# A change to a kernel

A Trainium2 kernel in raw Bass. Each change is traced through the code before it is run; then its result is given, and at the end why.

## The inputs

From the reference program:

~~~python
kernel_name = 'mk_adaln_d2_jaxref_r4_15f364'
~~~

The reference program's inputs, by name, type and shape:

~~~text
L0_attn_x: float32 [2, 1024, 512]
L0_attn_Wk: float32 [64, 512]
L0_attn_Wv: float32 [64, 512]
L0_attn_Wq: float32 [64, 512]
L0_attn_Wa_w: float32 [64, 512]
L0_attn_Wa_b: float32 [64]
L0_attn_lam: float32 [64]
L0_attn_norm_w: float32 [64]
L0_attn_Wo: float32 [512, 64]
L0_ffn_w_gate_up: float32 [4096, 512]
L0_ffn_w_proj: float32 [512, 2048]
L0_c: float32 [2, 512]
L0_wmod: float32 [512, 3072]
L1_attn_time_decay: float32 [512]
L1_attn_time_first: float32 [512]
L1_attn_time_mix_key: float32 [1, 1, 512]
L1_attn_time_mix_value: float32 [1, 1, 512]
L1_attn_time_mix_receptance: float32 [1, 1, 512]
L1_attn_Wk: float32 [512, 512]
L1_attn_Wv: float32 [512, 512]
L1_attn_Wr: float32 [512, 512]
L1_attn_Wo: float32 [512, 512]
L1_ffn_wq_gate: int32 [1408, 512]
L1_ffn_s_gate: float32 [1408]
L1_ffn_wq_up: int32 [1408, 512]
L1_ffn_s_up: float32 [1408]
L1_ffn_wq_down: int32 [512, 1408]
L1_ffn_s_down: float32 [512]
L1_c: float32 [2, 512]
L1_wmod: float32 [512, 3072]
~~~

## The kernel

This version passes the check below. Parts that the changes do not touch are left out, as marked.

~~~python
from contextlib import ExitStack
import math
import concourse.bass as bass
from concourse import mybir
F32 = mybir.dt.float32
BF16 = mybir.dt.bfloat16
F16 = mybir.dt.float16
I32 = mybir.dt.int32
ALU = mybir.AluOpType
ACT = mybir.ActivationFunctionType
AX = mybir.AxisListType
P = 128
B, S, D = 2, 1024, 512
KD = D // P
NS = 64
TG = 512
NJ = TG // P
NG = B * S // TG
GB = S // TG
NT = B * S // P
NC = S // P
H0 = 2048
H1 = 1408
# ... lines 24 to 33 stand in the diff
CODES = KD * 2 * H1 + M1 * D
CODE_PARTS = 32
ORDER = (0, 2, 1, 3)
SHARED = KD * (TG + 1) + 3 * KD * TG + KD * TG + 4 * KD * P + 8 * TG
PAIRS, DOWN_PAIRS = KD * H0 // D, M0 // 2
# ... lines 39 to 42 left out
WSTEPS = 7
# ... lines 44 to 46 left out
class Count:
# ... lines 48 to 54 left out
    def link(self, ins):
        self.did(ins)
        self.settle()
def at_chunk(scan, name, t):
    return scan[name][t % NC // HC][:, t // NC * HC + t % HC]
def at_group(scan, name, g):
    return scan[name][g % GB][:, g // GB * HC:(g // GB + 1) * HC]
def finish_section(nc, dve, c, keep, n, src, done, mark):
    a, j = SECTIONS[n]
    if j in KIND:
        kind = KIND[j]
        one, scale = (1.0 if kind in (1, 3) else 0.0), (HS if kind >= 2 else 1.0)
        dst = keep["modv"][:, a * 4 + kind].rearrange("p f b -> p (f b)")
        nc.vector.tensor_scalar(dst, src, one, scale, ALU.add, ALU.mult).then_inc(done, 1)
# ... lines 69 to 78 left out
    c.link(nc.vector.tensor_scalar(sgn, val, 0.0, 2.0, ALU.is_ge, ALU.mult))
    c.link(nc.vector.scalar_tensor_tensor(dst, sgn, -1.0, val, ALU.add, ALU.mult))
    c.link(nc.vector.tensor_scalar(dst, dst, 0.25, 0.5 if (a, j) == (1, 2) else 1.0, ALU.max, ALU.mult))
    ins = nc.vector.scalar_tensor_tensor(dst, sgn, -1.0, dst, ALU.add, ALU.mult)
    if (a, j) == (1, 5):
        c.link(ins)
        ins = nc.vector.tensor_tensor(dst, dst, keep["sdown"][:].unsqueeze(2).broadcast_to([P, KD, B]), ALU.mult)
    return ins
def head(nc, dram, keep, scan, sems, whole, ctx):
    def sb(name, shape, dt=F32):
        return ctx.enter_context(nc.sbuf_tensor(name, shape, dt))
    def pb(name, shape, dt=F32):
        return ctx.enter_context(nc.psum_tensor(name, shape, dt))
    def sem(name):
# ... lines 93 to 99 stand in the diff
    scan["LT"][0] = sb("LT", [P, NT // 2, 3, P])[:]
    MS = 3
# ... lines 102 to 124 left out
    state, kept, base, res, w, dw = ([scan[n][:, b] for b in range(B)] for n in ("state", "kept", "base", "res", "w", "dw"))
    err, sur = ([scan[n][:, b:b + 1] for b in range(B)] for n in ("err", "sur"))
    junk = [scan["junk"][:, b] for b in range(B)]
    okt, okp, okrow = lam[:, 0:B * HC], lam[:, NT:NT + 4], lam[0:1, NT + 4:NT + 8]
# ... lines 129 to 138 left out
    py = [pcum[:, 2 * NJ * NS - (B - b) * NS:2 * NJ * NS - (B - b - 1) * NS] for b in range(B)]
# ... lines 140 to 146 left out
    consts, act_steps, c_silu, lam_sig, dve_steps = (
        sem(n) for n in ("consts", "act_steps", "c_silu", "lam_sig", "dve_steps"))
# ... lines 149 to 160 left out
    (resid, res_out, squared, gated, w_ready, y_full, y_out, h_full, h_out, kept_ready, dw_ready, checked) = (
        [sem(f"{n}{b}") for b in range(B)] for n in (
            "resid", "res_out", "squared", "gated", "w_ready", "y_full", "y_out", "h_full", "h_out", "kept_ready",
            "dw_ready", "checked"))
# ... lines 165 to 172 stand in the diff
    def share(h, ops):
        h, n = h - TERNARY_FROM, HALVES - TERNARY_FROM
        return range(max(0, ops * h // n), max(0, min(ops, ops * (h + 1) // n)))
    def ternary_step(n):
        if n == 0:
            return 0, 0
        q, i = divmod(n - 1, WSTEPS)
        if q == PAIRS - 1:
            return q, i + 1
# ... lines 182 to 188 stand in the diff
    def _(sp):
        def load_x(u):
# ... lines 191 to 283 left out
    def _(act):
        def cast(q, i):
# ... lines 286 to 289 left out
            if i < 2:
                kind, dst, scale = ((ACT.Abs, wabs, 2.0), (ACT.Sign, wsgn, 1.0))[i]
                nc.scalar.activation(dst[:, q % 2], wraw[:, q % 2], kind, scale=scale).then_inc(w_cast, 1)
# ... lines 293 to 303 left out
        def squares(u):
# ... lines 305 to 307 left out
            nc.scalar.activation(sq[u % 2][:].rearrange("p j k d -> p j (k d)"), pp[:, :, 0:2 * NS],
                                 ACT.Square).then_inc(sq_ready, 1)
        def gate_tanh(u):
            act.wait_ge(z_ready, u + 1)
            nc.scalar.activation(z[u % 2], z[u % 2], ACT.Tanh, scale=0.5).then_inc(tanh_z, 1)
# ... lines 313 to 338 left out
        nc.scalar.activation(ctmp[:], cT[:], ACT.Tanh, scale=0.5).then_inc(act_steps, 1)
        act.wait_ge(params_in, 16 * 9)
        nc.scalar.activation(lam[:], lam[:], ACT.Exp, scale=-1.0).then_inc(act_steps, 1)
# ... lines 342 to 345 left out
        nc.scalar.activation(junk[0][:, 0, 0:1], ones[:, 0:1], ACT.Exp)
        def inputs(h):
            for u, i in stages(h):
                if 10 <= i < 10 + KD:
                    modulated(u, i - 10)
                elif i == 18:
                    squares(u)
                    gate_tanh(u)
                elif i == 20:
                    alphas(u)
                elif i == 21:
                    exponentials(u, 0)
                    exponentials(u, 1)
                elif i == 25:
                    keep_bt(u)
                if i in (25, 27, 29, 31):
                    transposed(u, (i - 25) // 2)
# ... lines 363 to 365 left out
        def kept_state(n, b):
# ... lines 367 to 369 left out
            nc.scalar.activation(kept[b], state[b][:, n % 2], ACT.Copy, scale=g1[:, b * NC + n:b * NC + n + 1]
                                 ).then_inc(kept_ready[b], 1)
        def surprise(n, r, b):
            src = base[b] if r == 0 else res[b]
            act.wait_ge(res_out[b], n * R + r + 1)
            nc.scalar.activation(junk[b][:, 0], src[:, 1], ACT.Square, accum_out=err[b]).then_inc(squared[b], 1)
            act.wait_ge(squared[b], n * R + r + 1)
            nc.scalar.activation(sur[b], err[b], ACT.Tanh, scale=0.5 / SURPRISE).then_inc(gated[b], 1)
# ... lines 378 to 386 stand in the diff
        def keep_y(n, b):
            for other in range(B):
                act.wait_ge(y_full[other], n + 1)
            nc.scalar.activation(keep["y"][:, b * NC + n], py[b], ACT.Copy).then_inc(y_out[b], 1)
        for h in range(FROM, 0):
            inputs(h)
            casts(h)
        act.wait_ge(ready, 2)
        for n in range(HC):
            for r in range(R):
                for b in range(B):
                    h = 2 * (n * R + r) + b
                    surprise(n, r, b)
                    if (r, b) == (1, 0) and n:
                        keep_y(n - 1, 0)
                        keep_y(n - 1, 1)
# ... lines 403 to 415 stand in the diff
    def _(pe):
        def section(n, part):
            a, j = SECTIONS[n]
            if part == 0:
                pe.wait_ge(wmod_in[n % MS], 16 * (n // MS + 1))
            for f in (2 * part, 2 * part + 1):
                for k in range(KD):
                    mm = nc.tensor.matmul(pcol[n][:, f * B:(f + 1) * B], wmod[:, n % MS, k, f * P:(f + 1) * P],
                                          csilu[:, a, k, :], start=(k == 0), stop=(k == KD - 1))
            if part:
                mm.then_inc(mod_ps, 1)
        def section_row(n):
            a, j = SECTIONS[n]
            pe.wait_ge(wmod_in[n % MS], 16 * (n // MS + 1))
            if n == 2:
                pe.wait_ge(kq_ready, 8)
            else:
                pe.wait_ge(mod_out, n)
            for k in range(KD):
                mm = nc.tensor.matmul(prow, csilu[:, a, k, :], wmod[:, n % MS, k, :], start=(k == 0), stop=(k == KD - 1))
            mm.then_inc(mod_row, 1)
        def section_columns(n):
            pe.wait_ge(mod_kept, n - 1)
            for f in range(KD):
                mm = nc.tensor.transpose(pcol[n][:, f * B:(f + 1) * B], wmod[0:B, n % MS, 0, f * P:(f + 1) * P], ident[0:B, 0:B])
            mm.then_inc(mod_ps, 1)
# ... lines 442 to 517 left out
        def inputs(h):
            for u, i in stages(h):
                if 10 <= i < 10 + KD:
                    feature_major(u, i - 10)
                elif 14 <= i < 14 + NJ:
                    projection(u, i - 14)
                elif i == 20:
                    cumulated(u, 0)
                    cumulated(u, 1)
                elif i in (25, 27, 29, 31):
                    transposes(u, (i - 25) // 2)
                elif i in (26, 28, 30, 32):
                    products(u, (i - 26) // 2)
# ... lines 531 to 535 left out
        def residual(n, r, b):
# ... lines 537 to 540 left out
            else:
                if r == 1:
                    pe.wait_ge(l_out, ORDER.index(t // NJ) * NJ + n % NJ + 1)
                pe.wait_ge(w_ready[b], n * R + r)
            if n or r:
                pe.wait_ge(res_out[b], n * R + r)
# ... lines 547 to 553 left out
        def states(n, b):
            pe.wait_ge(w_ready[b], n * R + R)
            if n % NJ == 0:
                pe.wait_ge(bt_kept, ORDER.index((b * NC + n) // NJ) + 1)
            if n:
                pe.wait_ge(h_out[b], n + 1)
            nc.tensor.matmul(ph[b], at_chunk(scan, "bt", b * NC + n), w[b][:, (n * R + REFINE) % 2], start=True, stop=True).then_inc(h_full[b], 1)
        def outputs(n, b):
            t = b * NC + n
# ... lines 563 to 567 left out
            nc.tensor.matmul(py[b], at_chunk(scan, "LT", t)[:, 2], w[b][:, (n * R + REFINE) % 2], start=True, stop=False)
            nc.tensor.matmul(py[b], at_chunk(scan, "kqT", t)[:, 2], state[b][:, n % 2], start=False, stop=True).then_inc(y_full[b], 1)
        for h in range(FROM, 0):
            means(h)
            inputs(h)
        pe.wait_ge(ready, 2)
        for n in range(HC):
            for r in range(R):
                for b in range(B):
                    h = 2 * (n * R + r) + b
                    residual(n, r, b)
                    means(h)
                    inputs(h)
                    if late_section(h)[1] == 0:
                        section_row(late_section(h)[0])
                    if late_section(h)[1] == 2:
                        section_columns(late_section(h)[0])
# ... lines 585 to 587 left out
                        else:
                            outputs(n - 1, 0)
                            outputs(n - 1, 1)
# ... lines 591 to 596 stand in the diff
        nc.tensor.transpose(pm[0][0:1, 0:P], okp[:, 3:4], ident[:]).then_inc(ok_t, 1)
    @block.vector
    def _(dve):
# ... lines 600 to 611 left out
        def norm_rows(u, j):
            if j == 0:
# ... lines 614 to 616 left out
                c.link(nc.vector.scalar_tensor_tensor(nmr[:], mv[:, :, 0], -1.0, rstd[:, u % 2], ALU.mult, ALU.mult))
# ... lines 618 to 646 left out
        def before(u):
            dve.wait_ge(cum_ready, u + 1)
            nc.vector.tensor_tensor(lprev[u % 2], pc, la[u % 2], ALU.subtract).then_inc(lp_ready, 1)
# ... lines 650 to 658 left out
        def tilted(u, i):
# ... lines 660 to 663 left out
            if i < 2:
                ins = nc.vector.tensor_tensor(kt[u % 2][:, :, i], chunk(scan["kq"], u)[:, :, i], upin[u % 2], ALU.mult)
            elif i == 2:
                if u >= 2:
                    dve.wait_ge(kt_full, (u - 1) * NJ)
                ins = nc.vector.tensor_tensor(qy[u % 2][:], chunk(scan["kq"], u)[:, :, 1], up[u % 2], ALU.mult)
            else:
# ... lines 671 to 673 left out
                ins = nc.vector.tensor_tensor(bt[u % 2][:], chunk(scan["kq"], u)[:, :, 0], be[u % 2], ALU.mult)
# ... lines 675 to 683 left out
        def section(n):
            dve.wait_ge(mod_ps, max(n + 1, 2))
            ins = finish_section(nc, dve, c, keep, n, pcol[n], mod_out, n + 1)
            if ins:
                ins.then_inc(row_out, 1)
        def ternary(q, i):
            if (q, i) != (0, 0):
                dve.wait_ge(w_steps, number[q, i] - 1)
            wt, scale = keep["wt"][:, 2 * q:2 * q + 2], wscale[:, q % 2]
            if i < 2:
                dve.wait_ge(mean_full, 2 * q + i + 1)
                ins = nc.vector.tensor_scalar(scale[:, i], pm[0], 1e-8, None, ALU.max, ALU.max,
                                              accum_out=wsmax[:, 2 * q + i:2 * q + i + 1])
            elif i == 2:
                ins = nc.vector.tensor_tensor(whash[:], scale, wabs[:, q % 2], ALU.is_lt)
            elif i == 3:
                dve.wait_ge(w_cast, 3 * q + 2)
                ins = nc.vector.tensor_tensor(whash[:], whash[:], wsgn[:, q % 2], ALU.mult)
            elif i == 4:
                ins = nc.vector.tensor_tensor(whash[:], whash[:], scale, ALU.mult)
            elif i == 5:
                dve.wait_ge(w_cast, 3 * q + 3)
                ins = nc.vector.tensor_tensor(whash[:], whash[:], wt, ALU.subtract)
            else:
                ins = nc.vector.tensor_tensor(wt, wt, whash[:], ALU.add)
# ... lines 709 to 728 left out
        nc.vector.tensor_scalar(cum[:], cum[:], half[:, 0:1], None, ALU.subtract).then_inc(ready, 1)
# ... lines 730 to 748 left out
        def inputs(h):
            for u, i in stages(h):
                if u and 0 <= i < NJ:
                    norm_stats(u, i)
                elif u and i == 4:
                    norm_sums(u)
                elif u and 6 <= i < 6 + NJ:
                    norm_rows(u, i - 6)
                elif i == 18:
                    gate_in(u)
                    values(u)
                elif i == 19:
                    lengths(u)
                    log_alphas(u)
                elif i == 20:
                    keys(u, 0)
                    keys(u, 1)
                elif i == 21:
                    before(u)
                    betas(u, 0)
                elif i == 22:
                    betas(u, 1)
                    if u:
                        growths(u).then_inc(ready, 1)
                    else:
                        c.did(growths(u))
                elif i in (23, 24):
                    tilted(u, 2 * (i - 23))
                    tilted(u, 2 * (i - 23) + 1)
                elif i == 25:
                    spans(u, 0)
                    spans(u, 1)
                elif i in (26, 28, 30, 32):
                    masked(u, (i - 26) // 2)
        def residual(n, r, b):
            t = b * NC + n
            dve.wait_ge(resid[b], n * R + r + 1)
            if r == 0:
                nc.vector.tensor_tensor(base[b], scan["v"][:, t:t + 1].broadcast_to([P, 2, NS]), pr[b], ALU.subtract
                                        ).then_inc(res_out[b], 1)
            else:
                nc.vector.tensor_tensor(res[b], base[b], pr[b], ALU.subtract).then_inc(res_out[b], 1)
        def weighted(n, r, b):
            src = base[b] if r == 0 else res[b]
# ... lines 793 to 802 stand in the diff
            t = b * NC + n
            dve.wait_ge(h_full[b], n + 1)
            dve.wait_ge(kept_ready[b], n + 1)
            if n:
                dve.wait_ge(y_full[b], n)
            if n >= NJ - 1:
# ... lines 809 to 818 stand in the diff
                ternary(*ternary_step(i))
        for h in range(FROM, 0):
            inputs(h)
            late(h)
        for n in range(HC):
# ... lines 824 to 835 stand in the diff
                for at in (h, h + 1):
# ... lines 837 to 858 stand in the diff
        c.link(nc.vector.tensor_reduce(okrow[:, 0:1], pm[0][0:1, 0:P], AX.X, ALU.min))
        c.link(nc.vector.tensor_copy(keep["settled"][:], okrow[:, 0:1]))
GENERAL = ("started", "rows_ready", "cols_full", "cols_ready", "beta_ready", "h_ready", "read_full", "e_ready", "err_full",
           "gate_ready", "w_ready", "diag_ready", "spread_full", "decay_ready", "y_full", "y_out", "back_full", "back_out")
def general_scan(nc, keep, scan, mem, banks, signals, ctx):
# ... lines 864 to 870 left out
    beta, h, first, e = part(NS, P), part(NS, P), part(NS, NT), part(NS, 2)
# ... lines 872 to 874 left out
    (started, rows_ready, cols_full, cols_ready, beta_ready, h_ready, read_full, e_ready, err_full, gate_ready, w_ready,
# ... lines 876 to 879 left out
    def _(dve):
        with dve.If(dve.value_load(keep["settled"][:]) == 0):
            nc.vector.memset(h[:], 0.0).then_inc(started, 1)
            for n in range(NT):
                nc.vector.memset(first[:, n:n + 1], 0.0 if n % NC == 0 else 1.0).then_inc(started, 1)
            dve.wait_ge(started, at[started] + NT + 1)
            with dve.Fori(0, NT) as n:
# ... lines 887 to 893 left out
                nc.vector.tensor_scalar(h[:], h[:], first[:, bass.ds(n, 1)], None, ALU.mult).then_inc(h_ready, 1)
                dve.wait_ge(beta_ready, at[beta_ready] + n * 2 + 1)
                nc.vector.tensor_tensor(beta[:], beta[:], cols[:, 0], ALU.mult).then_inc(beta_ready, 1)
                with dve.Fori(0, P) as t:
# ... lines 898 to 907 left out
                    nc.vector.scalar_tensor_tensor(w[:], gate[:], 1.0, e[:, 0:1], ALU.add, ALU.mult).then_inc(w_ready, 1)
                    dve.wait_ge(w_ready, at[w_ready] + s + 1)
# ... lines 910 to 920 left out
            dve.wait_ge(back_out, at[back_out] + NT)
    @block.scalar
    def _(act):
        with act.If(act.value_load(keep["settled"][:]) == 0):
            with act.Fori(0, NT) as n:
                with act.Fori(0, P) as t:
                    act.wait_ge(err_full, at[err_full] + n * P + t + 1)
                    nc.scalar.activation(gate[:], p_err[0:NS, 0:1], ACT.Tanh, scale=0.5 / SURPRISE).then_inc(gate_ready, 1)
# ... lines 929 to 954 left out
def groups(nc, dram, keep, scan, shared, sems, ctx):
    def sb(name, shape, dt=F32):
        return ctx.enter_context(nc.sbuf_tensor(name, shape, dt))
# ... lines 958 to 961 left out
    ident, ones, modv, gates, bmax = keep["ident"], keep["ones"], keep["modv"], keep["gates"], keep["bmax"]
    wdecay, first, mix = keep["wdecay"], keep["first"], keep["mix"]
# ... lines 964 to 969 left out
    ynT = hf[0:NS, 1]
    stats, mv, taken = sb("g_stats", [P, NJ, 6]), sb("g_mv", [P, NJ, 2]), sb("g_taken", [P, 1])
# ... lines 972 to 978 stand in the diff
        v = shared[:, taken_shared[0]:taken_shared[0] + n]
        taken_shared[0] += n
# ... lines 981 to 989 left out
    last, state = sb("last", [P, B, KD, 1]), sb("wkv_state", [P, B, 3, KD])
    omix, ndecay, nfirst = sb("omix", [P, 3, KD]), sb("ndecay", [P, KD]), sb("nfirst", [P, KD])
    wmod = [xs[2 + i] for i in range(2)]
    CUT = CODES // CODE_PARTS
    flat = xs[3][:].rearrange("p j d -> p (j d)")
    codes = flat[:, 0:2 * CUT].bitcast(I32).rearrange("p (s n) -> p s n", s=2)
# ... lines 996 to 1002 stand in the diff
    wdown1 = wproj.bitcast(F16)
    pg = [pb(f"g_g{i}", [P, TG]) for i in range(2)]
# ... lines 1005 to 1026 left out
    kept_ready, squared, gated_ready, w_ready, dw_ready, checked = (
        sems[f"{n}0"] for n in ("kept_ready", "squared", "gated", "w_ready", "dw_ready", "checked"))
    ROUNDS, CHUNKS, CASTS, TERNARY = HC * R, HC, 3 * PAIRS, WSTEPS * PAIRS
    WMOD_AT, WRAW_AT = (2 * 16, 2 * 16), (PAIRS // 2 * 16, PAIRS // 2 * 16)
    MT = (M0, M1)
# ... lines 1032 to 1043 stand in the diff
    STEPS = HC * (R + 1)
    SECTION, SECTION_PERIOD = 3, 6
    SETTLED_AT = 41
    def scan_step(q):
        n, odd = (q + PREFIX - 1, 0) if q < 0 else divmod(q - 1, 2)
        n += 0 if q < 0 else PREFIX - 1
        return (HC + n // (R + 1), n % (R + 1)) if 0 <= n < STEPS and not odd else None
    def round_no(n, r):
        return (n - HC) * R + r
    def section_part(q):
        n, stage = divmod(q - SECTION, SECTION_PERIOD)
        return n + EARLY_SECTIONS, stage
# ... lines 1056 to 1058 left out
    def code_parts(t):
        t -= CODES_FROM
        return range(CODE_PARTS * t // CODES_TILES, min(CODE_PARTS, CODE_PARTS * (t + 1) // CODES_TILES)) if t >= 0 else ()
# ... lines 1062 to 1087 left out
    def tensor_program(pe, tiles):
# ... lines 1089 to 1117 left out
        def scan_unit(n, r):
            w = scan["w"]
            if r < R:
                dst, full = take("res", n, r)
                if r:
                    pe.wait_ge(w_ready, ROUNDS + round_no(n, r))
# ... lines 1124 to 1137 left out
            pe.wait_ge(w_ready, ROUNDS + round_no(n, R))
# ... lines 1139 to 1154 left out
        def section(n):
            (a, j), i = SECTIONS[n], n - EARLY_SECTIONS
            dst, full = take("row", n)
            pe.wait_ge(wmod_in[i % 2], WMOD_AT[i % 2] + 16 * (i // 2 + 1))
            for k in range(KD):
                mm = nc.tensor.matmul(dst[0:B, :], keep["csilu"][:, a, k, :], wmod[i % 2][:, k, :],
                                      start=(k == 0), stop=(k == KD - 1))
            mm.then_inc(full, 1)
        def section_columns(n):
            dst, full = take("section", n)
            wait_freed(pe, "row", n)
            for f in range(KD):
                mm = nc.tensor.transpose(dst[:, f * B:(f + 1) * B], wmod[(n - EARLY_SECTIONS) % 2][0:B, 0, f * P:(f + 1) * P],
                                         ident[0:B, 0:B])
            mm.then_inc(full, 1)
# ... lines 1170 to 1216 left out
        def side(q):
            if scan_step(q):
                scan_unit(*scan_step(q))
            n, stage = section_part(q)
# ... lines 1221 to 1295 left out
    def vector_program(dve, tiles):
# ... lines 1297 to 1352 left out
        def gated(f, j):
# ... lines 1354 to 1359 left out
            if layer:
                ins = nc.vector.tensor_tensor(tmp[:, j % 2], pd[j][:], row, ALU.mult)
            else:
                root = wait_root(("sums", f))
                ins = nc.vector.scalar_tensor_tensor(tmp[:, j % 2], pd[j][:], root[:, j:j + 1], row, ALU.mult, ALU.mult)
# ... lines 1365 to 1372 left out
        def scan_evac(n, r):
            wait_full(dve, "res", n, r)
            src = bank("res", n, r)[:, 0:2 * B * NS].rearrange("p (b k d) -> p b k d", b=B, k=2)
            if r == 0:
                ins = nc.vector.tensor_tensor(scan["base"], scan_v[:, :, n:n + 1].broadcast_to([P, B, 2, NS]), src, ALU.subtract)
            else:
                ins = nc.vector.tensor_tensor(scan["res"], scan["base"], src, ALU.subtract)
            ins.then_inc(freed("res", n, r), 1)
        def weighted(n, r):
# ... lines 1382 to 1401 stand in the diff
                wait_full(dve, "y", n - 1)
            for b in range(B):
                t = b * NC + n
                ins = nc.vector.scalar_tensor_tensor(scan["state"][:, b, 1 - n % 2], bank("h", n)[0:NS, b * NS:(b + 1) * NS],
                                                     gh[:, t:t + 1], scan["kept"][:, b], ALU.mult, ALU.add)
            ins.then_inc(freed("h", n), 1)
        def scan_first(q):
            if scan_step(q):
                n, r = scan_step(q)
                if r < R:
# ... lines 1412 to 1424 stand in the diff
                nc.vector.tensor_tensor(okp[:, 3:4], okp[:, 0:1], okp[:, 2:3], ALU.mult).then_inc(ok_ready, 1)
            else:
# ... lines 1427 to 1429 left out
                c.link(nc.vector.tensor_copy(keep["settled"][:], okrow[:, 0:1]))
        def section(n):
            if n in GATE_ROWS and GATE_ROWS.index(n) >= 2:
                dve.wait_ge(row_kept, 16 * B * (GATE_ROWS.index(n) - 1))
            wait_full(dve, "section", n)
            ins = finish_section(nc, dve, c, keep, n, bank("section", n)[:, 0:KD * B], freed("section", n), use["section", n] // 2 + 1)
            if ins:
                ins.then_inc(row_out, 1)
        def ternary(p, i):
# ... lines 1439 to 1446 left out
            if i == 2:
                for half in range(2):
                    wait_freed(dve, "mean", p, half)
                ins = nc.vector.tensor_tensor(whash, wscale, wabs, ALU.is_lt)
            elif i == 3:
                dve.wait_ge(w_cast, CASTS + 3 * p + 2)
                ins = nc.vector.tensor_tensor(whash, whash, wsgn, ALU.mult)
            elif i == 4:
                ins = nc.vector.tensor_tensor(whash, whash, wscale, ALU.mult)
            elif i == 5:
                dve.wait_ge(w_cast, CASTS + 3 * p + 3)
                ins = nc.vector.tensor_tensor(whash, whash, wt, ALU.subtract)
            else:
                ins = nc.vector.tensor_tensor(wt, wt, whash, ALU.add)
# ... lines 1461 to 1482 left out
        def code_bound():
            c.settle()
            nc.vector.tensor_reduce(bmax[:, 5:6], wmax1[:], AX.X, ALU.max).then_inc(w1_max, 1)
# ... lines 1486 to 1517 left out
        def edge(i):
# ... lines 1519 to 1522 left out
            if ORDER[i] % GB:
                nc.vector.tensor_copy(hm[:, :, 0:1], last[:, b]).then_inc(edge_ready, 1)
# ... lines 1525 to 1536 left out
        def maxima(i, m):
# ... lines 1538 to 1545 left out
            nc.vector.tensor_tensor(kd[:], kd[:], run[:, 0, 0:TG], ALU.subtract).then_inc(d_ready, 1)
# ... lines 1547 to 1597 left out
        def side(q):
# ... lines 1599 to 1606 left out
            n, stage = section_part(q)
# ... lines 1608 to 1693 left out
    def scalar_program(act, tiles):
        def y_columns(i):
            wait_full(act, "yT", i)
            nc.scalar.activation(ynT, bank("yT", i)[0:NS, :], ACT.Copy, scale=keep["normw"][:]).then_inc(freed("yT", i), 1)
        def modulated(f, k):
# ... lines 1699 to 1706 left out
            nc.scalar.activation(h16[f % 2][:, 0, k], bank(key, k)[:], ACT.Identity, scale=sc, bias=bi).then_inc(h_ready, 1)
            nc.scalar.activation(hf[:, k % 2], bank(key, k)[:], ACT.Identity, scale=sc, bias=bi).then_inc(freed(key, k), 1)
        def modulated1(i, k):
# ... lines 1710 to 1713 left out
            nc.scalar.activation(hm[:, k, 1:TG + 1], bank(key, k)[:], ACT.Identity, scale=modv[:, 5, k, b:b + 1],
                                 bias=modv[:, 4, k, b:b + 1]).then_inc(freed(key, k), 1)
        def earlier(i, w, k):
# ... lines 1717 to 1722 left out
            nc.scalar.activation(xmix[:, w, k], hm[:, k, 0:TG], ACT.Copy, scale=omix[:, w, k:k + 1]).then_inc(pre_ready, 1)
# ... lines 1724 to 1729 left out
        def surprise(n, r):
            src, s = scan["res" if r else "base"], ROUNDS + round_no(n, r)
            wait_freed(act, "res", n, r)
            for b in range(B):
                ins = nc.scalar.activation(scan["junk"][:, b, 0], src[:, b, 1], ACT.Square, accum_out=err[:, b:b + 1])
            ins.then_inc(squared, 1)
            act.wait_ge(squared, s + 1)
            nc.scalar.activation(sur, err, ACT.Tanh, scale=0.5 / SURPRISE).then_inc(gated_ready, 1)
        def kept_state(n):
            if n > HC:
                wait_freed(act, "h", n - 1)
            for b in range(B):
# ... lines 1742 to 1749 stand in the diff
                ins = nc.scalar.activation(scan["junk"][:, b, 2], scan["w"][:, b, round_no(n, REFINE) % 2], ACT.Square,
                                           accum_out=size[:, t:t + 1])
            ins.then_inc(checked, 1)
# ... lines 1753 to 1755 left out
        def scan_part(q):
            if scan_step(q):
                n, r = scan_step(q)
                if r < R:
# ... lines 1760 to 1766 stand in the diff
            nc.scalar.activation(wmod[(n - EARLY_SECTIONS) % 2][0:B, 0], bank("row", n)[0:B, :], ACT.Copy
                                 ).then_inc(freed("row", n), 1)
        def cast(p, i):
# ... lines 1770 to 1773 left out
            dst, kind, scale = ((wabs, ACT.Abs, 2.0), (wsgn, ACT.Sign, 1.0),
                                (keep["wt"][:, 2 * (PAIRS + p):2 * (PAIRS + p) + 2], ACT.Copy, 1.0))[i]
            nc.scalar.activation(dst, wraw[:, p % 2], kind, scale=scale).then_inc(w_cast, 1)
# ... lines 1777 to 1780 left out
        def gate_tanh(t):
            layer, _, m, _ = place(t)
            act.wait_ge(gate_full, t + 1)
            scale = keep["sgate1"][:, m:m + 1] if layer else 0.5 / HS
            nc.scalar.activation(th[:], pg[0][:], ACT.Tanh, scale=scale).then_inc(th_ready, 1)
        def high_part(t):
# ... lines 1787 to 1791 left out
            if layer == 0:
# ... lines 1793 to 1796 left out
                nc.scalar.activation(sqh[:, m % 2], hid[:, t % 2], ACT.Square).then_inc(sq_ready, 1)
        def evacuated(i, m, w):
# ... lines 1799 to 1803 left out
            else:
                nc.scalar.activation(rt[:], bank(*key)[:], ACT.Tanh, scale=0.5).then_inc(freed(*key), 1)
        def slacks(i, m):
# ... lines 1807 to 1809 left out
            nc.scalar.activation(eb[:], kd[:], ACT.Relu, scale=-1.0, bias=wdecay[:, m:m + 1]).then_inc(relu_ready, 1)
            nc.scalar.activation(ea[:], kd[:], ACT.Relu, bias=ndecay[:, m:m + 1]).then_inc(relu_ready, 1)
            nc.scalar.activation(fa[:], kd[:], ACT.Relu, bias=first[:, m:m + 1]).then_inc(relu_ready, 1)
            nc.scalar.activation(fb[:], kd[:], ACT.Relu, scale=-1.0, bias=nfirst[:, m:m + 1]).then_inc(relu_ready, 1)
        def exponentials(i, m):
            act.wait_ge(relu_ready, (i * KD + m + 1) * 4)
            nc.scalar.activation(eb[:], eb[:], ACT.Exp, scale=-1.0)
            nc.scalar.activation(ea[:], ea[:], ACT.Exp, scale=-1.0).then_inc(e_out, 1)
            nc.scalar.activation(fa[:], fa[:], ACT.Exp, scale=-1.0)
            nc.scalar.activation(fb[:], fb[:], ACT.Exp, scale=-1.0).then_inc(f_out, 1)
# ... lines 1820 to 1827 left out
        def side(q):
            scan_part(q)
            n, stage = section_part(q)
# ... lines 1831 to 1922 left out
    def sync_program(sp, tiles):
# ... lines 1924 to 1960 left out
        def load_wmod(n):
            (a, j), i = SECTIONS[n], n - EARLY_SECTIONS
            if i >= 2:
                wait_full(sp, "section", n - 2)
# ... lines 1965 to 1974 left out
        def side(q):
# ... lines 1976 to 1978 left out
            n, stage = section_part(q)
# ... lines 1980 to 1997 left out
        for t in tiles:
# ... lines 1999 to 2006 left out
            if t == CODES_FROM + CODES_TILES:
                sp.wait_ge(steps, code_no[CODE_PARTS - 1])
                for i in range(2):
                    sp.wait_ge(codes_kept[i], 16 * CODE_PARTS // 2)
                load_x(3)
            o = t - M0 * (NG - 1)
            if o == 0:
                for s in range(2):
                    sp.wait_ge(codes_kept[s], 16 * CODE_PARTS // 2)
# ... lines 2016 to 2060 left out
_INS = ["x", "w4", "lam", "wab", "normw", "wo0", "wt", "c0", "wmod0", "decay", "first", "mix", "w1", "wo1",
        "codes", "sgate", "sup", "sdown", "c1", "wmod1"]
def build(nc, dram):
    with ExitStack() as whole:
        def sb(name, shape, dt=F32):
            return whole.enter_context(nc.sbuf_tensor(name, shape, dt))
        keep = {
# ... lines 2068 to 2070 left out
            "first": sb("first", [P, KD]), "mix": sb("mix", [P, 3, KD]), "modv": sb("modv", [P, 8, KD, B]),
            "sdown": sb("sdown", [P, KD]), "gcol": sb("gcol", [P, 4, KD * B]), "okay": sb("okay", [P, NT + 8]),
            "gates": sb("gates", [P, 4, B, D]), "y": sb("y", [P, NT, NS]), "settled": sb("settled", [1, 1], I32),
# ... lines 2074 to 2088 left out
        HT = NT // 2
        scan = {"kq": part(P, (NT, 2, NS)), "al": part(P, (NT, NS)), "v": part(P, (NT, NS)),
                "state": part(NS, (B, 2, NS)), "kept": part(NS, (B, NS)), "base": part(P, (B, 2, NS)),
                "res": part(P, (B, 2, NS)), "w": part(P, (B, 2, NS)), "dw": part(P, (B, NS)),
# ... lines 2093 to 2099 stand in the diff
        keep["wraw"], keep["wabs"], keep["wsgn"] = part(P, (2, 2, D)), part(P, (2, D), BF16), part(P, (2, D), BF16)
        keep["wscale"], keep["whash"] = part(P, (2, D), BF16), part(P, (2, D), BF16)
        dram["rows"] = nc.dram_tensor("gate_rows", (len(GATE_ROWS), B, D), F32).ap()
# ... lines 2103 to 2113 left out
def kernel(**inputs):
# ... lines 2115 to 2118 left out
    a = {n: _np.asarray(v) for n, v in inputs.items()}
# ... lines 2120 to 2128 left out
    arrays = {
# ... lines 2130 to 2134 left out
        "decay": columns(a["L1_attn_time_decay"]), "first": columns(a["L1_attn_time_first"]),
# ... lines 2136 to 2152 left out
~~~

## The check

Each version is built for the chip and then run in the instruction-level simulator with its race detector on. The run must end, and the outputs must be finite and agree with the reference within bounds. A version can fail by a data race, a semaphore race, a deadlock, NaN or inf, wrong values, a read of memory that it has not written, or a refusal by the build. The simulator fills memory that was never written with NaN and refuses most reads of bytes that still belong to an earlier tile.

## Change 1, to the kernel above

~~~diff
--- before.py
+++ after.py
@@ -24,10 +24,10 @@
 M0, M1 = H0 // P, H1 // P
 GROUP = 64
 MID = P // 2 - 1
-REFINE = 4
+REFINE = 3
 R = REFINE + 1
 HC = NC // 2
-SETTLED = 4e-12
+SETTLED, NEAR, RATE = 4e-12, 1.44e-9, 0.0025
 SPAN = 2.3e17
 HS = 16.0
 TOP, TINY = 2.0 ** 14, 1e-18
@@ -93,7 +93,7 @@
         sems[name] = whole.enter_context(nc.semaphore(name))
         return sems[name]
     ident, ones, groupmean, modv, bmax = keep["ident"], keep["ones"], keep["groupmean"], keep["modv"], keep["bmax"]
-    span, g1, gh, change, size = (scan[n] for n in ("span", "g1", "gh", "change", "size"))
+    span, g1, gh, change, prior, size = (scan[n] for n in ("span", "g1", "gh", "change", "before", "size"))
     cum, half, mask = sb("cum", [P, P]), sb("half", [P, 2]), sb("mask", [P, 3, P])
     bab, loga4, w4 = sb("bab", [P, NS]), sb("loga4", [P, NS]), sb("w4", [P, KD, 4 * NS])
     eh = sb("eh", [NS, NT, 2])
@@ -165,8 +165,9 @@
     ok_ready, ok_t = sem("ok_ready"), sem("ok_t")
     C_TANH, LAM_EXP, DECAY_EXP, LAM_LN = 1, 2, 3, 4
     HALVES = 2 * HC * R
-    BEGIN = (-26, -18, 6, 16)
+    BEGIN = (-26, -19, 5, 12)
     FROM, TERNARY_FROM = -28, -18
+    TAIL = range(HALVES, BEGIN[3] + 24)
     STEPS = WSTEPS * PAIRS
     def stages(h):
         return [(u, h - BEGIN[u] + 10) for u in range(NG)]
@@ -182,7 +183,7 @@
         return (q + 1, 0) if i == 3 else (q, i + 1 if i < 3 else i)
     number = {ternary_step(n): n + 1 for n in range(STEPS)}
     def late_section(h):
-        n, stage = divmod(h - BEGIN[3] - 11, 4)
+        n, stage = divmod(h - BEGIN[3] - 10, 4)
         return (n + 2, stage) if 0 <= n < EARLY_SECTIONS - 2 else (None, None)
     block = ctx.enter_context(nc.Block())
     @block.sync
@@ -378,9 +379,13 @@
         def section_row(n):
             act.wait_ge(mod_row, n - 1)
             nc.scalar.activation(wmod[0:B, n % MS, 0], prow, ACT.Copy).then_inc(mod_kept, 1)
+        def nearing(n, b):
+            act.wait_ge(dw_ready[b], 2 * n + 1)
+            nc.scalar.activation(junk[b][:, 1], dw[b], ACT.Square, scale=RATE ** 0.5,
+                                 accum_out=prior[:, b * NC + n:b * NC + n + 1]).then_inc(checked[b], 1)
         def settled(n, b):
             t = b * NC + n
-            act.wait_ge(dw_ready[b], n + 1)
+            act.wait_ge(dw_ready[b], 2 * n + 2)
             nc.scalar.activation(junk[b][:, 1], dw[b], ACT.Square, accum_out=change[:, t:t + 1])
             nc.scalar.activation(junk[b][:, 2], w[b][:, (n * R + REFINE) % 2], ACT.Square, accum_out=size[:, t:t + 1]
                                  ).then_inc(checked[b], 1)
@@ -403,13 +408,19 @@
                     inputs(h)
                     if r == 0 and n:
                         settled(n - 1, b)
-                    if r == 3:
+                    if r == R - 2:
                         kept_state(n, b)
+                    if r == R - 1:
+                        nearing(n, b)
                     if late_section(h)[1] == 0:
                         section_row(late_section(h)[0])
                     casts(h)
         for b in range(B):
             settled(HC - 1, b)
+        for h in TAIL:
+            inputs(h)
+            if late_section(h)[1] == 0:
+                section_row(late_section(h)[0])
         for b in range(B):
             keep_y(HC - 1, b)
     @block.tensor
@@ -591,6 +602,12 @@
                 if r == R - 1:
                     states(n, 0)
         states(HC - 1, 1)
+        for h in TAIL:
+            inputs(h)
+            if late_section(h)[1] == 0:
+                section_row(late_section(h)[0])
+            if late_section(h)[1] == 2:
+                section_columns(late_section(h)[0])
         for b in range(B):
             outputs(HC - 1, b)
         pe.wait_ge(ok_ready, 1)
@@ -793,10 +810,12 @@
             dve.wait_ge(gated[b], n * R + r + 1)
             dve.wait_ge(res_out[b], n * R + r + 1)
             if r == 0 and n:
-                dve.wait_ge(dw_ready[b], n)
+                dve.wait_ge(dw_ready[b], 2 * n)
             if r == 1 and n:
                 dve.wait_ge(y_full[b], n)
-                dve.wait_ge(checked[b], n)
+                dve.wait_ge(checked[b], 2 * n)
+            if r == R - 1:
+                dve.wait_ge(dw_ready[b], 2 * n + 1)
             nc.vector.scalar_tensor_tensor(w[b][:, (n * R + r) % 2], src[:, 0], sur[b], src[:, 0], ALU.mult, ALU.add
                                            ).then_inc(w_ready[b], 1)
         def states(n, b):
@@ -809,10 +828,10 @@
                 dve.wait_ge(ready, 3 + b)
             nc.vector.scalar_tensor_tensor(state[b][:, 1 - n % 2], ph[b], gh[:, t:t + 1], kept[b], ALU.mult, ALU.add
                                            ).then_inc(h_out[b], 1)
-        def changes(n, b):
-            dve.wait_ge(w_ready[b], n * R + R)
-            if n:
-                dve.wait_ge(checked[b], n)
+        def changes(n, b, last):
+            dve.wait_ge(w_ready[b], n * R + R - 1 + last)
+            if n or last:
+                dve.wait_ge(checked[b], 2 * n + last)
             nc.vector.tensor_tensor(dw[b], w[b][:, 0], w[b][:, 1], ALU.subtract).then_inc(dw_ready[b], 1)
         def late(h):
             for i in share(h, STEPS):
@@ -824,12 +843,16 @@
             for r in range(R):
                 h = 2 * (n * R + r)
                 residual(n, r, 0)
+                if r == R - 1:
+                    changes(n, 0, 0)
                 inputs(h)
                 late(h)
                 if r == 0 and n:
-                    changes(n - 1, 1)
+                    changes(n - 1, 1, 1)
                     states(n - 1, 1)
                 residual(n, r, 1)
+                if r == R - 1:
+                    changes(n, 1, 0)
                 weighted(n, r, 0)
                 inputs(h + 1)
                 late(h + 1)
@@ -837,22 +860,28 @@
                     if late_section(at)[1] == 3:
                         section(late_section(at)[0])
                 if r == R - 1:
-                    changes(n, 0)
+                    changes(n, 0, 1)
                     states(n, 0)
                 weighted(n, r, 1)
-        changes(HC - 1, 1)
+        changes(HC - 1, 1, 1)
         states(HC - 1, 1)
+        for h in TAIL:
+            inputs(h)
+            if late_section(h)[1] == 3:
+                section(late_section(h)[0])
         dve.wait_ge(w_steps, WSTEPS * PAIRS)
         c.did(nc.vector.tensor_reduce(bmax[:, 2:3], wsmax[:], AX.X, ALU.max))
         c.did(nc.vector.tensor_reduce(okp[:, 1:2], span[:], AX.X, ALU.max))
         c.settle()
         c.did(nc.vector.tensor_scalar(okp[:, 2:3], okp[:, 1:2], SPAN, None, ALU.is_le))
         for b in range(B):
-            dve.wait_ge(checked[b], HC)
+            dve.wait_ge(checked[b], 2 * HC)
         c.settle()
-        halves = [a[:].rearrange("p (b n) -> p b n", b=B)[:, :, 0:HC] for a in (size, change)]
-        c.link(nc.vector.scalar_tensor_tensor(okt.rearrange("p (b n) -> p b n", b=B), halves[0], SETTLED, halves[1],
-                                              ALU.mult, ALU.is_ge))
+        whole_size, last, first = (a.rearrange("p (b n) -> p b n", b=B)[:, :, 0:HC] for a in (size[:], change[:], prior[:, 0:NT]))
+        limit = okt.rearrange("p (b n) -> p b n", b=B)
+        c.link(nc.vector.scalar_tensor_tensor(limit, whole_size, SETTLED, first, ALU.mult, ALU.max))
+        c.link(nc.vector.scalar_tensor_tensor(limit, whole_size, NEAR, limit, ALU.mult, ALU.min))
+        c.link(nc.vector.tensor_tensor(limit, limit, last, ALU.is_ge))
         c.link(nc.vector.tensor_reduce(okp[:, 0:1], okt, AX.X, ALU.min))
         nc.vector.tensor_tensor(okp[:, 3:4], okp[:, 0:1], okp[:, 2:3], ALU.mult).then_inc(ok_ready, 1)
         dve.wait_ge(ok_t, 1)
@@ -972,7 +1001,7 @@
     ROOTS = 4 * NG + NG
     var, rstd, power = sb("g_var", [P, ROOTS, NJ]), sb("g_rstd", [P, ROOTS, NJ]), sb("g_power", [P, NJ])
     nmr, ysum = sb("g_nmr", [P, NJ]), sb("g_ysum", [P, NJ])
-    bnd, fac, wmax1 = sb("bnd", [P, 8]), sb("fac", [P, 8]), sb("wmax1", [P, CODE_PARTS])
+    bnd, fac, wmax1 = sb("bnd", [P, 8]), sb("fac", [P, 8]), scan["before"]
     taken_shared = [0]
     def part(*shape):
         n = math.prod(shape)
@@ -996,7 +1025,7 @@
     codes16 = flat[:, 2 * CUT:3 * CUT].bitcast(F16).rearrange("p (s n) -> p s n", s=2)
     wraw, wabs, wsgn, wscale, whash = (keep[n] for n in ("wraw", "wabs", "wsgn", "wscale", "whash"))
     okt, okp, okrow = keep["okay"][:, 0:NT], keep["okay"][:, NT:NT + 4], keep["okay"][0:1, NT + 4:NT + 8]
-    g1, gh, change, size, err, sur = (scan[n] for n in ("g1", "gh", "change", "size", "err", "sur"))
+    g1, gh, change, prior, size, err, sur = (scan[n] for n in ("g1", "gh", "change", "before", "size", "err", "sur"))
     scan_v = scan["v"].rearrange("p (b n) d -> p b n d", b=B)
     wgu, wproj = keep["wgu"], keep["wproj"]
     wgu1 = wgu.bitcast(F16)
@@ -1032,12 +1061,12 @@
     TILES = NG * (M0 + M1)
     ADDS = M0 - 2
     PREP = (None, 26, 74, 122, 179, 201, 245, 278)
-    ATT = [54 + 56 * i for i in range(NG)]
+    ATT = [54 + 54 * i for i in range(NG)]
     SUMS = [3 * M0 * (i + 1) + 1 for i in range(NG)]
     SPLIT = M0 + 1
     CODES_FROM, CODES_TILES = SPLIT, 22
     BOUND = 3 * (CODES_FROM + CODES_TILES) + 3
-    PERIOD, FIRST = 9, 11
+    PERIOD, FIRST = 8, 11
     MIXES = (((0, 0),), ((0, 1),), ((0, 2), (1, 0)), ((0, 3), (1, 1), (2, 0)), ((1, 2), (1, 3), (2, 1)), ((2, 2), (2, 3)))
     mix_no = {m: n for n, m in enumerate(sum(MIXES, ()))}
     PREFIX = 7
@@ -1382,20 +1411,24 @@
             src, s = scan["res" if r else "base"], round_no(n, r)
             dve.wait_ge(gated_ready, ROUNDS + s + 1)
             if r == 0 and n > HC:
-                dve.wait_ge(dw_ready, n)
+                dve.wait_ge(dw_ready, 2 * n)
             if r == 1 and n > HC:
                 wait_full(dve, "h", n - 1)
                 wait_full(dve, "y", n - 1)
-                dve.wait_ge(checked, n)
+                dve.wait_ge(checked, 2 * n)
+            if r == R - 1:
+                dve.wait_ge(dw_ready, 2 * n + 1)
             for b in range(B):
                 ins = nc.vector.scalar_tensor_tensor(scan["w"][:, b, s % 2], src[:, b, 0], sur[:, b:b + 1], src[:, b, 0],
                                                      ALU.mult, ALU.add)
             ins.then_inc(w_ready, 1)
+        def changes(n, last):
+            dve.wait_ge(w_ready, ROUNDS + round_no(n, R - 1 + last))
+            if n > HC or last:
+                dve.wait_ge(checked, 2 * n + last)
+            nc.vector.tensor_tensor(scan["dw"], scan["w"][:, :, 0], scan["w"][:, :, 1], ALU.subtract).then_inc(dw_ready, 1)
         def states(n):
-            dve.wait_ge(w_ready, ROUNDS + round_no(n, R))
-            if n > HC:
-                dve.wait_ge(checked, n)
-            nc.vector.tensor_tensor(scan["dw"], scan["w"][:, :, 0], scan["w"][:, :, 1], ALU.subtract).then_inc(dw_ready, 1)
+            changes(n, 1)
             wait_full(dve, "h", n)
             dve.wait_ge(kept_ready, n + 1)
             if n > HC:
@@ -1412,13 +1445,17 @@
                     scan_evac(n, r)
                 else:
                     states(n)
+                if r == R - 1:
+                    changes(n, 0)
         def scan_second(q):
             if scan_step(q) and scan_step(q)[1] < R:
                 weighted(*scan_step(q))
         def settled(stage):
             if stage == 0:
-                dve.wait_ge(checked, NC)
-                c.link(nc.vector.scalar_tensor_tensor(okt, size[:], SETTLED, change[:], ALU.mult, ALU.is_ge))
+                dve.wait_ge(checked, 2 * NC)
+                c.link(nc.vector.scalar_tensor_tensor(okt, size[:], SETTLED, prior[:, 0:NT], ALU.mult, ALU.max))
+                c.link(nc.vector.scalar_tensor_tensor(okt, size[:], NEAR, okt, ALU.mult, ALU.min))
+                c.link(nc.vector.tensor_tensor(okt, okt, change[:], ALU.is_ge))
                 c.link(nc.vector.tensor_reduce(okp[:, 0:1], okt, AX.X, ALU.min))
                 c.link(nc.vector.tensor_reduce(okp[:, 1:2], scan["span"][:], AX.X, ALU.max))
                 c.link(nc.vector.tensor_scalar(okp[:, 2:3], okp[:, 1:2], SPAN, None, ALU.is_le))
@@ -1742,8 +1779,15 @@
                 ins = nc.scalar.activation(scan["kept"][:, b], scan["state"][:, b, n % 2], ACT.Copy,
                                            scale=g1[:, b * NC + n:b * NC + n + 1])
             ins.then_inc(kept_ready, 1)
+        def nearing(n):
+            act.wait_ge(dw_ready, 2 * n + 1)
+            for b in range(B):
+                t = b * NC + n
+                ins = nc.scalar.activation(scan["junk"][:, b, 1], scan["dw"][:, b], ACT.Square, scale=RATE ** 0.5,
+                                           accum_out=prior[:, t:t + 1])
+            ins.then_inc(checked, 1)
         def outputs(n):
-            act.wait_ge(dw_ready, n + 1)
+            act.wait_ge(dw_ready, 2 * n + 2)
             for b in range(B):
                 t = b * NC + n
                 nc.scalar.activation(scan["junk"][:, b, 1], scan["dw"][:, b], ACT.Square, accum_out=change[:, t:t + 1])
@@ -1760,7 +1804,9 @@
                     surprise(n, r)
                 else:
                     outputs(n)
-                if r == 3:
+                if r == R - 1:
+                    nearing(n)
+                if r == R - 2:
                     kept_state(n)
         def section_row(n):
             wait_full(act, "row", n)
@@ -2093,7 +2139,7 @@
                 "junk": part(P, (B, 3, NS), BF16),
                 "LT": [None, part(P, (HT, 3, P))], "kqT": [None, part(NS, (HT, 3, P))], "bt": [None, part(P, (HT, NS))],
                 "err": sb("err", [P, B])[:], "sur": sb("sur", [P, B])[:], "span": sb("span", [P, 2 * NG]),
-                "g1": sb("g1", [NS, NT]), "gh": sb("gh", [NS, NT]), "change": sb("change", [P, NT]), "size": sb("size", [P, NT])}
+                "g1": sb("g1", [NS, NT]), "gh": sb("gh", [NS, NT]), "change": sb("change", [P, NT]), "before": sb("before", [P, CODE_PARTS]), "size": sb("size", [P, NT])}
         later = taken[0]
         scan["kqT"][0], scan["bt"][0] = part(NS, (HT, 3, P)), part(P, (HT, NS))
         taken[0] = later
~~~

### Trace

**Step 1. The diff in order.**
- Constants: `REFINE` 4→3, so `R` is 5→4; `NEAR` and `RATE` added.
- Head: `prior = scan["before"]` is a new name.
- `BEGIN` becomes (-26,-19,5,12); `TAIL = range(HALVES, BEGIN[3]+24)`; `late_section` offset 11→10.
- Head ACT: `nearing` reads `dw[b]`, writes `junk[b][:,1]` and a `prior` column, increments `checked[b]`. `settled` waits 2n+2. `kept_state` runs at R-2. A TAIL loop is added.
- Head PE: TAIL loop before the last `outputs`.
- Head DVE: `weighted` waits doubled, plus one at r==R-1; `changes(n,b,last)` runs twice per chunk; TAIL; final test of three ops.
- Groups: `wmax1` becomes `scan["before"]`; `ATT` spacing 54, `PERIOD` 8.
- Groups DVE: `changes`, `states`, `weighted`, `settled`. ACT: `nearing`, waits, `scan_part`.
- Build: `before` is [P,32] fp32.

**Step 2. Slots of w.** HC = 4, R = 4, so slot `(n*R+r)%2` is r%2: r=0→0, 1→1, 2→0, 3→1. The final weights of each chunk sit in slot 1, and the readers' index `(n*R+REFINE)%2` = (4n+3)%2 = 1 agrees. Next chunk's r=0 writes slot 0, the same opposite-slot relation as with R=5.

**Step 3. Head, chunk 0, b=0.** At r=3 DVE issues `residual(0,3,0)`, then `changes(0,0,0)`, which waits `w_ready[0]`≥3 (r=2 written) and takes slot 0 minus slot 1, that is r=2 minus r=1. `dw_ready[0]`=1. Could `weighted(0,3,0)` overwrite slot 1 under that read? Its `dve.wait_ge(dw_ready[b], 2 * n + 1)` demands 1. Then `changes(0,0,1)` waits `w_ready[0]`≥4 and `checked[0]`≥1. That increment is from `nearing(0,0)`, so dw is not overwritten while read. `dw_ready`=2, `settled(0,0)` waits 2, `checked`=2.

**Step 4. Middle and last chunk.** n=2: the first `changes` needs `checked`≥4 (settled(1)), the second 5. n=3: needs 6 and 7; the last settled gives 8, and the ending waits `2 * HC` = 8. `weighted(n,0)` waits `dw_ready`≥2n, which is both subtractions of the previous chunk. `weighted(n,1)` writes slot 1 after `y_full`≥n and `checked`≥2n, so the PE and ACT readers of the old slot 1 are finished. The junk column alternates between `nearing` and `settled`; each waits for a dw whose producer waited for the preceding `checked`, which orders the two ACT writes.

**Step 5. Deadlock among these?** DVE blocks at `changes(n,0,1)` until `nearing(n,0)`. ACT issues that at the first half of r=3, after `surprise(n,3,0)`, `inputs(h)`; it needs only `dw_ready[0]`=2n+1, issued by DVE before its own `inputs(h)`. For b=1, DVE's `changes(n,1,0)` precedes `weighted(n,3,0)`, ACT's `nearing(n,1)` is at h+1, and `changes(n,1,1)` comes in the next round. No cycle. After the loop, DVE `changes(3,1,1)` precedes TAIL, so ACT's `settled(3,1)` clears before its own TAIL.

**Step 6. Schedule of preparation.** HALVES = 32. Group u=3 has i = h-2: TAIL is h=32..35, i=30..33, the same last i=33 that the old h=39 reached. PE, ACT and DVE all run `inputs` there; `masked(3,3)` (i=32) falls at h=34. Casts, means and ternary steps are shared over h below HALVES, so they need no tail.
`ready` reaches 3 at `growths(2)`, i=22, h=17, and 4 at `growths(3)`, h=24. `states(3,0)` at h=30 waits 3 and `states(3,1)` waits 4: both are met earlier.
L for u=1: i=26 is h=-3; the residual at n=0, r=1, b=1 is h=3.

**Step 7. Spacing 7 between u and u+1 (was 8 and 10).** Does any engine reach a reuse before its release? u+1's i=10 meets u's i=17: PE does `projection(u,3)` before `feature_major(u+1,0)`, since `stages` goes by u. u+1's i=14 meets i=21, after keys at 20. u+1's i=25 meets i=32: `products(u,3)` precedes `transposes(u+1,0)`, and `masked(u,3)` precedes `spans`. `cumulated(2)` is at h=15 (n=1, r=3) and `cumulated(3)` at h=22 (n=2, r=3), the same rounds as before (16 and 26 with R=5). Waits in `cumulated` and `outputs` that guard the bank `py` shares are left out, so this remains a risk.

**Step 8. Late sections.** Stage 0 for n=2 is h=22, where u=3 has i=20. PE issues `cumulated(3,·)` and then `section_row(2)`, waiting `kq_ready`≥8; the 8th is from DVE `keys(3,1)` at the same h, issued before DVE's `late` and `weighted`. PE holds nothing those keys need that comes later. Section 2's stage 3 is h=25, before `section_row(3)` at h=26 waits `mod_out`≥3. Section 4, if early, has stage 2 at 32 and stage 3 at 33; TAIL runs both on PE and DVE, and its ACT row copy was at h=30.

**Step 9. Groups.** ROUNDS = 16 equals the head's final `w_ready0`. n=4: `changes(4,0)` waits 16+3=19, no `checked`; the head already waited 8. `dw_ready0` goes 8→9, `nearing(4)` waits 9 and gives `checked`=9; `weighted(4,3)` waits 9; `changes(4,1)` waits 20 and 9; `outputs(4)` waits 10. n=7 ends at `checked`=16, what `settled` waits (`2 * NC`). `nearing` is at step r=3 and the wait at step r=4, so no engine meets it early. Steps: 20 units, last at q=27, well before 41.

**Step 10. The shared `before` tensor.** Does `wmax1` overwrite `prior`? `prior[:, 0:NT]` is last read by DVE in `settled(0)`, at SETTLED_AT 41, with `c.link` waiting for completion. Code parts begin at tile 17; BOUND counts three sides per tile, so q about 51. The writer of `wmax1` is left out, but the schedule puts it after. All 16 columns of `prior` are written: head n<4, groups n=4..7. The head reads only `0:HC` of each batch.

**Step 11. Legality and values.** New operands are SBUF fp32 or accumulator outputs, besides the BF16 `junk`, on all 128 partitions. `scale=RATE ** 0.5` inside Square gives 0.0025·d². The limit is min(NEAR·size, max(SETTLED·size, prior)) ≥ last change; in-place elementwise is the same stream. Three rather than four refinements changes y slightly, and the test falls back to the general scan otherwise. Space: 128 B moves to the outer scope; head grows by 128 B; the total cannot be formed. Effects of `ATT` and `PERIOD` lie in omitted lines; ATT 54,108,162,216 stay above SUMS 49,97,145,193.

**Step 12. Weighing.** No fault follows from the printed lines. The riskiest access is the early `changes` reading slot 1 just before `weighted(n,R-1)` overwrites it, closed by `dve.wait_ge(dw_ready[b], 2 * n + 1)`. What remains is the tightened schedule, where a hang or an unordered access to a shared bank could hide. The forecast is a pass.

Verdict before the run: it passes the check (chance of passing: 73 in 100).

### Result

The version failed with a data race.

~~~text
RaceCondition: Single-core race (core 0)
READ(gates) without proper synchronization with prior op WRITE(gates) that updates x_in1 to 16, but this READ only waited on x_in1 >= 0. The prior op is SDMA packets on HWDGE queue of SP (qSPDynamicHW) engines 0,1,2,3,4,5,6,7,8,9,10,11,12,13,14,15 (#6 on engine 0).
Prior Instruction I-58 :  SP DMACopy out=[dt.float32@gates_set+2048:[[4096, 128], [512, 4], [1, 512]]] in=[dt.float32@in_x_set+524288:[[512, 128], [65536, 4], [1, 512]]] queue=qSPDynamicHW mode=Copy oob_is_err=True cce_op=AluOpType.bypass single_packet=False ant_dge_precooked=True  update:S[x_in1]+=16
Current Instruction I-1384 : DVE BNStats out=[dt.float32@ln_stats_set+6:[[24, 128], [1, 6]]] in=[dt.float32@gates_set+2560:[[4096, 128], [1, 512]]]  update:S[dve_steps]++1
~~~

## Trying a fix

The message says that DVE's BNStats I-1384 reads `gates` from element 2560 without waiting for `x_in1`, which DMA I-58 raises to 16 after filling `gates` from element 2048. The source offset 524288 is row 1024, so the load belongs to u=1. The read starts 512 elements in, and the output is `ln_stats_set+6`: this is j=1, not j=0. `stages` gives u=1 the stage i = h + 29 under `BEGIN[1]` = -19. Stage 0 therefore falls at h=-29, but `range(FROM, 0)` starts at -28, where i is already 1. `norm_stats(1, 0)` is never issued, and likely the `x_in1` wait with it. The change moved `BEGIN[1]` from -18 and left `FROM` behind. A repair must issue stage 0 of u=1. Lowering `FROM` to -29 does so and keeps the new schedule; restoring -18 would undo its spacing of seven. Stages 0 of u=2 and u=3 fall at -5 and 2, inside the loops.

~~~diff
--- before.py
+++ after.py
@@ -167,5 +167,5 @@
     HALVES = 2 * HC * R
     BEGIN = (-26, -19, 5, 12)
-    FROM, TERNARY_FROM = -28, -18
+    FROM, TERNARY_FROM = -29, -18
     TAIL = range(HALVES, BEGIN[3] + 24)
     STEPS = WSTEPS * PAIRS
~~~

At h=-29 the vector program now issues `norm_stats(1, 0)`, so its statistics are written and the likely wait on `x_in1` precedes every later read. For u=0 the extra half is stage 7, where none of the printed stages acts, and `share` is empty before -18, so no ternary step moves. Left-out uses of `FROM` and the tightened spacing, which this race may have hidden, remain the risk. A pass is more likely than not. Chance of passing: 76 in 100.

The patched version passed the check.

The run confirms that moving `FROM` to -29 is enough for the check; the patched version was not run on a chip. The patch cures the fault: stage 0 of group 1 is issued again. It gives up no part of the change, and the new `BEGIN`, `TAIL` and spacing of seven stay. That the `x_in1` wait stands in `norm_stats(1, 0)` remains a reading of left-out lines, as the try said with "likely".

## Why change 1 failed

The deciding rule comes from `return [(u, h - BEGIN[u] + 10) for u in range(NG)]` and `for h in range(FROM, 0)`: `FROM` may not exceed the half at which group 1's stage 0 falls. Before the change `FROM` equalled that half exactly, which protected the first call.

A chip is exposed too. The Trainium skill's DMA page says that data has landed only once the full increment of 16 arrived. Even with luck in timing, block 0 of group 1 would use statistics never computed for it (not run).

The trace in hindsight. Step 7 treated the new `BEGIN` mainly as a spacing: "Spacing 7 between u and u+1 (was 8 and 10)". It compared i=10 with i=17 and i=14 with i=21, and never computed where group 1's i=0 falls. Step 6 counted the upper end with care, h=32 to 35 against `TAIL`, but did not check the lower end. Step 1 listed `BEGIN` and did not note that `FROM` stayed at -28 on the next line.

One subtraction, `BEGIN[1]` - 10, compared with `FROM`, would have shown the loss. The recounts in steps 2, 3 and 4 hold. Step 12's "No fault follows from the printed lines" is false: the printed offsets, loop bound and branch show a dropped `norm_stats` call.

To carry over. When a software pipeline's start offsets move, compute the first and last loop index at which each group has a stage that does work, and compare both with the loop bounds. A stage at which no branch acts, such as stage 0 of group 0 here, may fall outside them. A skipped first stage can take a DMA wait away as well as its work.
